# A change to a kernel

A Trainium2 kernel in raw Bass. Each change is traced through the code before it is run; then its result is given, and at the end why.

## The inputs

From the reference program:

~~~python
kernel_name = 'mk_decoder_preln_d2_seqx_r4_f9c74f'
~~~

The reference program's inputs, by name, type and shape:

~~~text
x: float32 [8, 112, 512]
ctx_2048: float32 [8, 375, 512]
pos_BxS2: int32 [8, 375]
itok_BxS_4096_4607: int32 [8, 112]
L0_attn_Wq: float32 [512, 512]
L0_attn_Wk: float32 [512, 512]
L0_attn_Wv: float32 [512, 512]
L0_attn_Wo: float32 [512, 512]
L0_xattn_wq: float32 [512, 512]
L0_xattn_bq: float32 [512]
L0_xattn_wkv: float32 [1024, 512]
L0_xattn_bkv: float32 [1024]
L0_xattn_wp: float32 [512, 512]
L0_xattn_bp: float32 [512]
L0_ffn_ln_w: float32 [512]
L0_ffn_ff_ln_w: float32 [512]
L0_ffn_wq: float32 [512, 2048]
L0_ffn_wk: float32 [512, 512]
L0_ffn_wv: float32 [512, 512]
L0_ffn_wo: float32 [2048, 512]
L0_ffn_wg: float32 [512, 16]
L0_ffn_w1: float32 [16, 512, 512]
L0_ffn_w3: float32 [16, 512, 512]
L0_ffn_w2: float32 [16, 512, 512]
L1_attn_Wq: float32 [512, 512]
L1_attn_bq: float32 [512]
L1_attn_Bq: float32 [16, 512]
L1_attn_Aq: float32 [512, 16]
L1_attn_Wk: float32 [512, 512]
L1_attn_bk: float32 [512]
L1_attn_Bk: float32 [16, 512]
L1_attn_Ak: float32 [512, 16]
L1_attn_Wv: float32 [512, 512]
L1_attn_bv: float32 [512]
L1_attn_Bv: float32 [16, 512]
L1_attn_Av: float32 [512, 16]
L1_attn_Wo: float32 [512, 512]
L1_attn_bo: float32 [512]
L1_attn_Bo: float32 [16, 512]
L1_attn_Ao: float32 [512, 16]
L1_xattn_Wq: float32 [2048, 512]
L1_xattn_Wk: float32 [512, 512]
L1_xattn_Wv: float32 [512, 512]
L1_xattn_Wo: float32 [512, 2048]
L1_xattn_q_norm_w: float32 [128]
L1_xattn_k_norm_w: float32 [128]
L1_ffn_gate_w: float32 [16, 512]
L1_ffn_w1: float32 [16, 704, 512]
L1_ffn_w2: float32 [16, 512, 352]
L1_ffn_shared_w1: float32 [1408, 512]
L1_ffn_shared_w2: float32 [512, 704]
~~~

## The kernel

This version passes the check below. Parts that the changes do not touch are left out, as marked.

~~~python
from contextlib import ExitStack
import numpy as np
import concourse.bass as bass
from concourse import mybir
F32 = mybir.dt.float32
F32R = mybir.dt.float32r
I32 = mybir.dt.int32
U32 = mybir.dt.uint32
BF16 = mybir.dt.bfloat16
ALU = mybir.AluOpType
ACT = mybir.ActivationFunctionType
AX = mybir.AxisListType
B = 8
T = 112
# ... lines 15 to 19 left out
C = 375
# ... lines 21 to 26 left out
class Core:
    def __init__(self, nc, ins, out, ctx):
# ... lines 29 to 35 left out
        self.ident = ctx.enter_context(nc.sbuf_tensor("ident", [128, 128], F32))
# ... lines 37 to 44 left out
class Stage:
    def __init__(self, core, name):
        self.core, self.nc, self.name, self.ctx, self.own_sems = core, core.nc, name, ExitStack(), []
# ... lines 48 to 61 left out
    def sb(self, name, shape, dt=F32):
        return self.ctx.enter_context(self.nc.sbuf_tensor(f"{self.name}_{name}", shape, dt))
    def psum(self, banks=8):
        if self.shared is not None:
            return self.shared.banks(banks)
        return self.ctx.enter_context(self.nc.psum_tensor(f"{self.name}_psum", [128, 8, 512], F32))
# ... lines 68 to 77 left out
class Order:
# ... lines 79 to 84 left out
    def wait(self, value=None):
        self.eng.wait_ge(self.sem, self.base + self.n if value is None else value)
    def turn(self, turn, per_turn, start=0):
        self.base, self.n = turn * per_turn + start, 0
# ... lines 89 to 123 left out
def reuse(eng, sem, value):
    if not isinstance(value, int) or value > 0:
        eng.wait_ge(sem, value)
NO_ITEM = 16.0 * TT + N_ROUTED - 1
def shared_and_route_stage(core, name, w_up, w_down, experts, chunks, to, gate, top_k, routing, h_rows, next_raw, acc, out_done):
    with Stage(core, name) as s:
# ... lines 130 to 145 left out
        E, W = N_ROUTED, routing.n_items
# ... lines 147 to 151 left out
        earlier = s.sb("earlier", [128, E, E])
# ... lines 153 to 156 left out
        before = s.sb("before", [128, 128])
# ... lines 158 to 169 left out
        ps = s.psum()
# ... lines 171 to 182 left out
        items = 2 * n_c
# ... lines 184 to 290 left out
        def _(dve):
# ... lines 292 to 393 left out
            steps = route()
# ... lines 395 to 414 left out
        def _(pe):
# ... lines 416 to 428 left out
            def expert(e):
# ... lines 430 to 441 left out
                for m in range(TT):
                    tok = slice(m * 128, (m + 1) * 128)
                    if m == 0:
                        pe.wait_ge(a_ready, items * e + n_c)
                    if (m + 1) * 128 > HALF and m * 128 <= HALF:
                        pe.wait_ge(a_ready, items * (e + 1))
# ... lines 448 to 457 left out
        self.n_items = (TT * top_k + N_ROUTED - 1 + 1) // 4 * 4 + 2
# ... lines 459 to 488 left out
def routed_expert_stage(core, name, routing, w_up, w_down, chunks, h_rows, acc, raw, next_raw=(), acc_out=None, last_stores=None):
    with Stage(core, name) as s:
        E, W = N_ROUTED, routing.n_items
# ... lines 492 to 515 left out
        ps = s.psum()
# ... lines 517 to 526 left out
        last = acc_out is not None
# ... lines 528 to 826 left out
        self.ps = self.ctx.enter_context(self.nc.psum_tensor(f"{self.name}_psum", [128, 8, 512], F32))
# ... lines 828 to 856 left out
class RopeQkvPart:
    def __init__(self, g, name, half, eps, wq, wk, wv, q_to, k_to, v_to, q_tables, k_tables, tables_from, first, last_stores):
        core, ps = g.core, g.ps
        n_blocks, n_rot, n_items = 6, 5 * TT, 6 * TT
        heads = 256 // half
        R, LR, MM_BANKS, T_BANKS = 3, 3, (0, 1, 2, 3), (4, 5)
# ... lines 863 to 880 left out
        self.steps = n_items + LR + 1
# ... lines 882 to 884 left out
        def heads_of(ap):
            return ap.rearrange("p (h a d) -> p h a d", h=heads, a=2)
# ... lines 887 to 893 left out
        def sync(sp):
# ... lines 895 to 901 left out
            for step in range(self.steps):
# ... lines 903 to 911 left out
        def tensor(pe):
            for step in range(self.steps):
                if step < n_items:
                    n, t = step // TT, step % TT
                    tok = slice(t * 128, (t + 1) * 128)
# ... lines 917 to 926 left out
                if 0 <= i < n_rot:
                    pe.wait_ge(z_ready, i + 1)
                    reuse(pe, t_ready, i - len(T_BANKS) + 1)
                    for c in range(4):
                        last = pe.transpose(ps[:, T_BANKS[i % len(T_BANKS)], c * 128:(c + 1) * 128], z[:, i % R, c * 128:(c + 1) * 128], core.ident[:, :])
                    last.then_inc(z_used, 1)
                yield
        def scalar(act):
            for step in range(self.steps):
                for n, part in splits_at(step):
                    u, ks = n % 2, slice(2 * part, 2 * part + 2)
# ... lines 938 to 957 left out
                if eps is not None and 0 <= i < n_rot:
                    act.wait_ge(z_added, i + 1)
                    act.wait_ge(rstd_done, i + 1)
                    for h in range(heads):
                        cols = slice(h * 2 * half, (h + 1) * 2 * half)
                        last = act.activation(z[:, i % R, cols], z[:, i % R, cols], ACT.Copy, scale=rstd[:, i % R, h:h + 1])
# ... lines 964 to 967 left out
        def vector(dve):
            dve.wait_ge(tables_in, 16 * len(tables_from))
            for step in range(self.steps):
                for n, part in splits_at(step):
                    u, ks = n % 2, slice(2 * part, 2 * part + 2)
                    dve.wait_ge(hi_ready, 2 * (n - 1) + part + 1)
                    dve.tensor_tensor(w_lo[:, u, ks, :], w_raw[:, u, ks, :], w_hi[:, u, ks, :].bitcast(F32), ALU.subtract).then_inc(w_ready, 1)
                if step < n_items:
# ... lines 976 to 981 left out
                    else:
                        r = i % R
                        cos_t, sin_t = (k_tables if i // TT == 4 else q_tables)
                        shape = [128, heads, 2, half]
# ... lines 986 to 988 left out
                        dve.tensor_tensor(heads_of(straight[:, r, :]), heads_of(src), cos_t[:, t, :, :].unsqueeze(1).to_broadcast(shape), ALU.mult)
                        dve.tensor_tensor(heads_of(crossed[:, r, :]), heads_of(src)[:, :, ::-1, :],
                                          sin_t[:, t, :, :].unsqueeze(1).to_broadcast(shape), ALU.mult).then_inc(x_read, 1)
                        if eps is not None:
                            reuse(dve, rstd_done, i - R + 1)
                            dve.tensor_reduce(ss[:, r, :], square[:, r, :].rearrange("p (h d) -> p h d", h=heads), AX.X, ALU.add).then_inc(ss_done, 1)
# ... lines 995 to 997 left out
        def gpsimd(pool):
# ... lines 999 to 1001 left out
            for step in range(self.steps):
                if step < n_rot:
# ... lines 1004 to 1006 left out
                    both = pool.tensor_tensor(z[:, r, :], straight[:, r, :], crossed[:, r, :], ALU.add)
                    if eps is None:
                        both.then_inc(z_ready, 1)
                    else:
                        both.then_inc(z_added, 1)
# ... lines 1012 to 1016 left out
class QkvPart:
    def __init__(self, g, name, weights, q_to, k_to, v_to, banks, biases=None, lora=None, lora_banks=None, rows=None, first=None, others=None, early=None):
        core, ps = g.core, g.ps
# ... lines 1020 to 1053 left out
        self.steps, self.first_half = len(order), 15 + (KC + 2) * int(early is not None)
# ... lines 1055 to 1133 left out
        def vector(dve):
            for kind, i in order:
# ... lines 1136 to 1145 left out
                if kind == "weight":
                    n = i
                    if lora:
                        if ("low_rank", n) not in order:
                            low_rank_low(dve, n)
                        for c in range(KC):
                            bank = lora_banks[c] if n < 3 else banks[c % n_b]
                            dve.wait_ge(lora_done, KC * n + c + 1)
                            dve.wait_ge(raw_in[n % 2], raw_landed(n, KC - 1))
                            dve.scalar_tensor_tensor(w_raw[:, n % 2, c, :], ps[:, bank, :], 0.5, w_raw[:, n % 2, c, :],
# ... lines 1156 to 1168 left out
                bank = banks[i % n_b]
                if n < 2:
                    to, src = stage[:, i % 4, 0:HALF], ps[:, bank, 0:HALF]
# ... lines 1172 to 1175 left out
                elif biases:
                    dve.tensor_tensor(stage[0:T, i % 4, :], ps[0:T, bank, :], b_row[:, :], ALU.add).then_inc(evac, 1)
                else:
                    dve.tensor_copy(stage[0:T, i % 4, :], ps[0:T, bank, :]).then_inc(evac, 1)
                yield
        def tensor(pe):
            seen = set()
            for kind, i in order:
# ... lines 1184 to 1186 left out
                if kind == "part":
                    pe.wait_ge(lora_lo_ready, 1)
                    cols = slice(i * 128, (i + 1) * 128)
# ... lines 1190 to 1193 left out
                if kind == "weight":
                    n = i
                    if lora:
# ... lines 1197 to 1199 left out
                        for c in range(KC):
                            bank = lora_banks[c] if n < 3 else banks[c % n_b]
# ... lines 1202 to 1205 left out
                            cols = slice(c * 128, (c + 1) * 128)
                            products(pe, ps[:, bank, :], lambda k: (lora_hi[:, 0, cols], lora_lo[:, 0, cols]),
# ... lines 1208 to 1215 left out
                for k in range(KC):
                    if n not in seen and n >= skip:
                        pe.wait_ge(w_ready[n], k + 1)
                    if n < 2:
                        tok, cols = slice(half * HALF, (half + 1) * HALF), slice(j * 128, (j + 1) * 128)
                        hi, lo = core.hT_hi[:, k, tok], core.hT_lo[:, k, tok]
                        pairs = ((w_hi[n][:, k, cols], hi), (w_hi[n][:, k, cols], lo), (w_lo[n][:, k, cols], hi))
                    else:
                        b = half * HB + j
                        tok = slice(b * T, (b + 1) * T)
# ... lines 1226 to 1236 left out
class SelfAttentionPart:
    def __init__(self, g, name, dh, made_by, q_at, k_at, v_at, heads, scale, s_banks, t_banks, o_banks, mask=None, mask_op=None, tiles=None):
        core, ps = g.core, g.ps
        group, W = 4, 2
        n_items = heads // group
        n_steps = n_items // W
        row_groups = 128 // dh
        n_kv = heads if dh == 32 else heads // 4
        cq, ck = heads // row_groups, n_kv // row_groups
        RING, LT, LE = 6, 2, 2
        self.n_items, self.steps, self.lead = 2 * n_steps, 2 + 2 * (B * n_steps + LE), 2 * LE
# ... lines 1248 to 1250 left out
        else:
# ... lines 1252 to 1254 left out
            v = g.sb(f"{name}_v", [T, 2, n_kv * (dh + 1) + 128])
        def landed(b):
            return b // 2 + 1 - int(loaded and b % 2 == 0)
        p = g.sb(f"{name}_p", [T, RING, group, T])
        pt = g.sb(f"{name}_pt", [T, W, group, T])
        mask_sb = g.sb(f"{name}_mask", [T, T]) if mask else None
        mx = g.sb(f"{name}_mx", [T, RING, group])
        rinv = g.sb(f"{name}_rinv", [T, 2, group])
        O_RING, per_group = 4, 512 // (group * dh)
        self.o = o = g.sb(f"{name}_o", [T, O_RING, 512])
        self.evacs_per_group, self.o_ring, self.turned = per_group, O_RING, False
        qk_in, v_in = g.sems(f"{name}_qk_in", 2), g.sems(f"{name}_v_in", 2)
        ones_set, mask_in = g.sem(f"{name}_ones_set"), g.sem(f"{name}_mask_in")
        s_done, mask_done, mx_ready, less_ready, exp_done, t_done, pt_ready, pv_done, rinv_ready, o_evac = (
            g.sem(f"{name}_{n}") for n in ("s_done", "mask_done", "mx_ready", "less_ready", "exp_done", "t_done", "pt_ready",
                                           "pv_done", "rinv_ready", "o_evac"))
        self.o_evac, self.o_used = o_evac, None
        n_all = B * n_steps
        N_S, N_T, N_O = len(s_banks), len(t_banks), len(o_banks)
        def rows_of(n):
            r = n % row_groups
            return slice(r * dh, (r + 1) * dh)
        def chunks_of(n, j):
            return (j, j) if dh == 32 else (n // 2 * 4 + j, n // 2)
        def kv_of(n, j):
            return 4 * j + n if dh == 32 else n
        def pair(step, lag=0):
            at = step - lag
            return [(W * at + u, W * at + u - at // n_steps * n_items) for u in range(W)] if 0 <= at < n_all else []
        def sync(sp):
# ... lines 1285 to 1287 left out
            def load_qk(b):
# ... lines 1289 to 1291 left out
                reuse(sp, s_done, (b - 1) * n_items)
                sp.dma_start(q[u], q_at(b).rearrange("(c p) t -> p c t", p=128)).then_inc(qk_in[u], 16)
                sp.dma_start(k[:, u, :, :], k_at(b).rearrange("(c p) t -> p c t", p=128)).then_inc(qk_in[u], 16)
            def load_v(b):
# ... lines 1296 to 1298 left out
                reuse(sp, pv_done, (b - 1) * n_items)
                sp.dma_start(v[:, u, 0:n_kv * (dh + 1)].rearrange("p (h e) -> p h e", e=dh + 1)[:, :, 0:dh],
                             v_at(b).rearrange("t (h d) -> t h d", d=dh)).then_inc(v_in[u], 16)
# ... lines 1302 to 1305 left out
            for step in range(n_all + LE):
                b, n = step // n_steps + 1, step % n_steps
                if b < B and n == 0:
                    load_qk(b)
                if b < B and n == min(2, n_steps - 1):
# ... lines 1311 to 1313 left out
        def gpsimd(pool):
# ... lines 1315 to 1318 left out
            for step in range(n_all + LE):
                for i, n in pair(step) if mask else []:
                    pool.wait_ge(mx_ready, i + 1)
                    pool.tensor_tensor(p[:, i % RING, :, :], p[:, i % RING, :, :], mx[:, i % RING, :].unsqueeze(2).to_broadcast([T, group, T]),
# ... lines 1323 to 1325 left out
        def tensor(pe):
            yield
            yield
            for step in range(n_all + LE):
                for i, n in pair(step, LT):
                    pe.wait_ge(exp_done, i + 1)
                    reuse(pe, pt_ready, i - N_T + 1)
                    for j in range(group):
                        last = pe.transpose(ps[0:T, t_banks[i % N_T], j * T:(j + 1) * T], p[:, i % RING, j, :], core.ident[0:T, 0:T])
                    last.then_inc(t_done, 1)
                both = pair(step)
                if both:
                    b = step // n_steps
                    if step % n_steps == 0:
                        reuse(pe, qk_in[b % 2], 32 * landed(b))
                    reuse(pe, mask_done if mask else less_ready, both[-1][0] - N_S + 1)
                    for j in range(group):
                        for i, n in both:
                            rows, (c_q, c_k) = rows_of(n), chunks_of(n, j)
                            last = pe.matmul(ps[0:T, s_banks[i % N_S], j * T:(j + 1) * T], q[b % 2][rows, c_q, :],
                                             k[rows, b % 2, c_k, :], start=True, stop=True)
                            if j == group - 1:
                                last.then_inc(s_done, 1)
                yield
                for i, n in pair(step, LT):
                    b = i // n_items
                    if n == 0:
                        reuse(pe, v_in[b % 2], 16 * landed(b))
                    pe.wait_ge(pt_ready, i + 1)
                    reuse(pe, o_evac, i - N_O + 1)
                    for j in range(group):
                        first = kv_of(n, j) * (dh + 1)
                        last = pe.matmul(ps[0:T, o_banks[i % N_O], j * 128:(j + 1) * 128], pt[:, i % W, j, :],
                                         v[:, b % 2, first:first + 128], start=True, stop=True)
                    last.then_inc(pv_done, 1)
                yield
        def vector(dve):
            if mask:
                dve.wait_ge(mask_in, 16)
            yield
            yield
            for step in range(n_all + LE):
                for i, n in pair(step):
                    dve.wait_ge(s_done, i + 1)
                    src = ps[0:T, s_banks[i % N_S], 0:group * T].rearrange("p (g s) -> p g s", g=group)
                    reuse(dve, t_done, i - RING + 1)
                    if mask:
                        dve.tensor_tensor(p[:, i % RING, :, :], src, mask_sb[:, :].unsqueeze(1).to_broadcast([T, group, T]),
                                          mask_op).then_inc(mask_done, 1)
                        dve.wait_ge(mask_done, i + 1)
                        src = p[:, i % RING, :, :]
                    dve.tensor_reduce(mx[:, i % RING, :], src, AX.X, ALU.max).then_inc(mx_ready, 1)
                    if not mask:
                        dve.wait_ge(mx_ready, i + 1)
                        dve.tensor_tensor(p[:, i % RING, :, :], src, mx[:, i % RING, :].unsqueeze(2).to_broadcast([T, group, T]),
                                          ALU.subtract).then_inc(less_ready, 1)
                yield
                for i, n in pair(step, LE):
                    unit, part = i // per_group, i % per_group
                    dve.wait_ge(pv_done, i + 1)
                    out = ps[0:T, o_banks[i % N_O], :].rearrange("p (g e) -> p g e", e=128)
                    dve.reciprocal(rinv[:, i % 2, :], out[:, :, dh]).then_inc(rinv_ready, 1)
                    dve.wait_ge(rinv_ready, i + 1)
                    if part == 0:
                        reuse(dve, self.o_used, unit - O_RING + 1)
                    if dh == 32:
                        to = o[:, unit % O_RING, :].rearrange("p (c r d) -> p c r d", r=4, d=dh)[:, :, n, :]
                    else:
                        to = o[:, unit % O_RING, part * group * dh:(part + 1) * group * dh].rearrange("p (h d) -> p h d", h=group)
                    dve.tensor_tensor(to, out[:, :, 0:dh], rinv[:, i % 2, :].unsqueeze(2).to_broadcast([T, group, dh]),
                                      ALU.mult).then_inc(o_evac, 1)
                yield
        def scalar(act):
            yield
            yield
            for step in range(n_all + LE):
                for i, n in pair(step, LT):
                    act.wait_ge(t_done, i + 1)
                    reuse(act, pv_done, i - W + 1)
                    src = ps[0:T, t_banks[i % N_T], 0:group * T].rearrange("p (i t) -> p i t", i=group)
                    act.copy(pt[:, i % W, :, :], src).then_inc(pt_ready, 1)
                yield
                for i, n in pair(step):
                    act.wait_ge(less_ready, i + 1)
                    act.activation(p[:, i % RING, :, :], p[:, i % RING, :, :], ACT.Exp, scale=scale).then_inc(exp_done, 1)
                yield
        g.part(name, sync=sync, gpsimd=gpsimd, tensor=tensor, vector=vector, scalar=scalar)
class CrossAttentionPart:
    def __init__(self, g, name, q_at, k_at, v_at, key_chunks, scale, s_banks, t_banks, o_bank, tiles):
        core, ps = g.core, g.ps
        dh, n_items, W, group = 32, 16, 4, 4
# ... lines 1417 to 1428 stand in the diff
        neg = g.sb(f"{name}_neg", [T, RING])
        mx = g.sb(f"{name}_mx", [T, RING])
        rsum = g.sb(f"{name}_rsum", [T, 2, n_items])
        rinv = g.sb(f"{name}_rinv", [T, 2, n_items])
        by_value = g.sb(f"{name}_by_value", [128, n_groups, T])
        self.o = o = g.sb(f"{name}_o", [T, O_RING, 512])
        qk_in, v_in = g.sems(f"{name}_qk_in", 2), g.sems(f"{name}_v_in", 2)
        s_done, mx_ready, neg_ready, exp_done, t_done, pt_ready, pv_done, o_copied, o_turned, o_evac, rinv_ready = (
            g.sem(f"{name}_{n}") for n in ("s_done", "mx_ready", "neg_ready", "exp_done", "t_done", "pt_ready", "pv_done",
                                           "o_copied", "o_turned", "o_evac", "rinv_ready"))
        self.o_evac, self.o_used = o_evac, None
        n_k = len(k_at(0))
        def rows_of(h):
            r = h % group
            return slice(r * dh, (r + 1) * dh)
        def items(step, lag=0):
            at = step - lag
            return [W * at + u for u in range(W)] if 0 <= at < n_all else []
        def closed(step, lag, per):
            at = step - lag
            return at // per if 0 <= at < n_all and at % per == per - 1 else None
        def sync(sp):
            yield
            def load_qk(b):
                u = b % 2
                reuse(sp, s_done, (b - 1) * n_items)
                sp.dma_start(q[:, u, :, :], q_at(b).rearrange("(c p) t -> p c t", p=128)).then_inc(qk_in[u], 16)
                for cols, src in k_at(b):
                    sp.dma_start(k[:, u, :, cols], src.rearrange("(c p) t -> p c t", p=128)).then_inc(qk_in[u], 16)
            def load_v(b):
                reuse(sp, pv_done, (b - 1) * n_groups)
# ... lines 1460 to 1466 stand in the diff
                if b < B and n == LP:
# ... lines 1468 to 1557 stand in the diff
                    if h == 0:
# ... lines 1559 to 1566 stand in the diff
    def __init__(self, g, name, q_at, k_at, v_at, key_chunks, scale, s_banks, t_banks, o_bank, tiles):
        core, ps = g.core, g.ps
        dh, n_items, W, group = 128, 16, 2, 4
        S, nch = sum(key_chunks), len(key_chunks)
        offs = [sum(key_chunks[:c]) for c in range(nch)]
        n_steps, n_groups = n_items // W, n_items // group
        RING, LT, LP = 3 * W, 2, 2
        LE = LP
        N_S, N_T = len(s_banks), len(t_banks)
        n_all = B * n_steps
        self.steps, self.lead, self.turned = 2 + 2 * (n_all + LE), 2 * LE, True
        q, k, v = tiles
        p = g.sb(f"{name}_p", [T, RING, S])
        pt = g.sb(f"{name}_pt", [128, 2, nch, group, T])
        neg = g.sb(f"{name}_neg", [T, RING, 1])
        mx = g.sb(f"{name}_mx", [T, RING, 1])
        rsum = g.sb(f"{name}_rsum", [T, RING])
        rinv = g.sb(f"{name}_rinv", [T, RING])
        qk_in, v_in = g.sems(f"{name}_qk_in", 2), g.sems(f"{name}_v_in", 2)
        s_done, mx_ready, neg_ready, exp_done, rinv_ready, p_ready, t_done, pt_ready, pv_done = (
            g.sem(f"{name}_{n}") for n in ("s_done", "mx_ready", "neg_ready", "exp_done", "rinv_ready", "p_ready", "t_done",
                                           "pt_ready", "pv_done"))
        self.ot_done, self.o_used = pv_done, None
        n_k = len(k_at(0))
        def items(step, lag=0):
            at = step - lag
            return [W * at + u for u in range(W)] if 0 <= at < n_all else []
        def closed(step, lag, per):
            at = step - lag
            return at // per if 0 <= at < n_all and at % per == per - 1 else None
        def ot_view(i):
            return ps[:, o_bank, 0:group * T].rearrange("p (c t) -> p c t", c=group)
        self.ot_view = ot_view
        def sync(sp):
            yield
            def load_qk(b):
                u = b % 2
                reuse(sp, s_done, (b - 1) * n_items)
                sp.dma_start(q[:, u, :, :], q_at(b).rearrange("(c p) t -> p c t", p=128)).then_inc(qk_in[u], 16)
                for cols, src in k_at(b):
                    sp.dma_start(k[:, u, :, cols], src.rearrange("(c p) t -> p c t", p=128)).then_inc(qk_in[u], 16)
            def load_v(b):
                reuse(sp, pv_done, (b - 1) * n_groups)
                for c, (n, src) in enumerate(zip(key_chunks, v_at(b))):
                    sp.dma_start(v[0:n, b % 2, c, :], src).then_inc(v_in[b % 2], 16)
            yield
            for step in range(n_all + LE):
                b, n = step // n_steps + 1, step % n_steps
                if b < B and n == (1 if b == 1 else 0):
                    load_qk(b)
                if b < B and n == LP:
                    load_v(b)
                yield
                yield
        def gpsimd(pool):
            yield
            yield
            for step in range(n_all + LE):
                for i in items(step, 1):
                    r = i % RING
                    pool.wait_ge(rinv_ready, i // W + 1)
                    pool.tensor_tensor(p[:, r, :], p[:, r, :], rinv[:, r:r + 1].to_broadcast([T, S]), ALU.mult).then_inc(p_ready, 1)
                yield
                yield
        def tensor(pe):
            yield
            yield
            for step in range(n_all + LE):
                for t in items(step, LT):
                    pe.wait_ge(p_ready, t + 1)
                    reuse(pe, pt_ready, t - N_T + 1)
                    for c in range(nch):
                        n = key_chunks[c]
                        last = pe.transpose(ps[0:n, t_banks[t % N_T], c * T:(c + 1) * T], p[:, t % RING, offs[c]:offs[c] + n],
                                            core.ident[0:T, 0:T])
                    last.then_inc(t_done, 1)
                for i in items(step):
                    b, h = i // n_items, i % n_items
                    if h == 0:
                        reuse(pe, qk_in[b % 2], (b + 1) // 2 * 16 * (1 + n_k))
                    reuse(pe, exp_done, i - N_S + 1)
                    pe.matmul(ps[0:T, s_banks[i % N_S], 0:S], q[:, b % 2, h, :],
                              k[:, b % 2, h // group, :], start=True, stop=True).then_inc(s_done, 1)
                yield
                gr = closed(step, LP, group // W)
                if gr is not None:
                    b, j = gr // n_groups, gr % n_groups
                    if j == 0:
                        reuse(pe, v_in[b % 2], (b + 1) // 2 * 16 * nch)
                    pe.wait_ge(pt_ready, (gr + 1) * group)
                    reuse(pe, self.o_used, gr)
                    for c in range(nch):
                        n = key_chunks[c]
                        last = pe.matmul(ps[:, o_bank, 0:group * T], v[0:n, b % 2, c, j * dh:(j + 1) * dh],
                                         pt[0:n, gr % 2, c, :, :].rearrange("p h t -> p (h t)"), start=(c == 0), stop=(c == nch - 1))
                    last.then_inc(pv_done, 1)
                yield
        def vector(dve):
            yield
            yield
            for step in range(n_all + LE):
                before = items(step, 1)
                if before:
                    r = before[0] % RING
                    dve.wait_ge(exp_done, before[-1] + 1)
                    dve.reciprocal(rinv[:, r:r + W], rsum[:, r:r + W]).then_inc(rinv_ready, 1)
                for i in items(step):
                    r = i % RING
                    dve.wait_ge(s_done, i + 1)
                    reuse(dve, exp_done, i - RING + 1)
                    dve.tensor_reduce(mx[:, r, :], ps[0:T, s_banks[i % N_S], 0:S], AX.X, ALU.max).then_inc(mx_ready, 1)
                    dve.wait_ge(mx_ready, i + 1)
                    dve.tensor_scalar(neg[:, r, :], mx[:, r, :], -scale, None, ALU.mult).then_inc(neg_ready, 1)
                yield
                yield
        def scalar(act):
            yield
            yield
            for step in range(n_all + LE):
                for t in items(step, LT):
                    act.wait_ge(t_done, t + 1)
                    reuse(act, pv_done, t // group - 1)
                    src = ps[:, t_banks[t % N_T], 0:nch * T].rearrange("p (i t) -> p i t", i=nch)
                    to = pt[:, t // group % 2, :, t % group, :]
                    same = sum(n == key_chunks[0] for n in key_chunks)
                    act.copy(to[0:key_chunks[0], 0:same, :], src[0:key_chunks[0], 0:same, :])
                    act.copy(to[0:key_chunks[-1], same, :], src[0:key_chunks[-1], same, :]).then_inc(pt_ready, 1)
                yield
                for i in items(step):
                    r = i % RING
                    act.wait_ge(neg_ready, i + 1)
                    reuse(act, t_done, i - RING + 1)
                    act.activation(p[:, r, :], ps[0:T, s_banks[i % N_S], 0:S], ACT.Exp, bias=neg[:, r, :], scale=scale,
                                   accum_out=rsum[:, r:r + 1]).then_inc(exp_done, 1)
                yield
        g.part(name, sync=sync, gpsimd=gpsimd, tensor=tensor, vector=vector, scalar=scalar)
class WeightSplitPart:
    def __init__(self, g, name, src, w_hi, w_lo):
        core = g.core
# ... lines 1706 to 1722 left out
        def vector(dve):
            yield
            for j in range(B):
                cols = slice(j * piece, (j + 1) * piece)
# ... lines 1727 to 1730 left out
class OutNormPart:
    def __init__(self, g, name, attention, n_k, w_hi, w_lo, weights_ready, banks, free=None, bias=None, quantise_in=False, norm="ln",
                 h0=None, rms_w=None, rms_eps=1e-5, rows_to=None, h=None):
        core, ps, x = g.core, g.ps, g.core.x
        turned_in = attention.turned
        o, n_o = (None, 0) if turned_in else (attention.o, attention.o_ring)
# ... lines 1737 to 1759 left out
        vec_in, bias_added, expo_set, oq_ready, t_done, hi_ready, lo_ready, mm_done, h0_added, added, h_ready, ht_done, ht_hi_ready, ht_ready = (
            g.sem(f"{name}_{n}") for n in ("vec_in", "bias_added", "expo_set", "oq_ready", "t_done", "hi_ready", "lo_ready", "mm_done",
# ... lines 1762 to 1764 left out
        self.ht_ready, attention.o_used = ht_ready, (lo_ready if turned_in else oq_ready if quantise_in else t_done)
        o_split = hi_ready if quantise_in else lo_ready
        ot_done = attention.ot_done if turned_in else t_done
# ... lines 1768 to 1773 left out
        self.steps = 1 + (B - 1) * stride + TURN + 1
        self.stride, self.n_g, self.shift = stride, n_g, shift
        def each(eng, phase):
            yield
            for step in range(self.steps - 1):
# ... lines 1779 to 1823 left out
        def vector(dve):
# ... lines 1825 to 1838 left out
            def scale_of(s, src):
                do(dve.tensor_reduce(s[:, 0:1], src, AX.X, ALU.max, apply_absolute_value=True))
                do(dve.tensor_scalar(s[:, 1:2], s[:, 0:1], 1.0 / 127.0, 1e-8, ALU.mult, ALU.max))
                do(dve.reciprocal(s[:, 2:3], s[:, 1:2]))
            def phase(b, at):
# ... lines 1844 to 1846 left out
                if at == TURN:
                    dve.wait_ge(ht_hi_ready, b + 1)
                    tok = slice(b * T, (b + 1) * T)
                    dve.tensor_tensor(core.hT_lo[:, :, tok], t_view, core.hT_hi[:, :, tok].bitcast(F32), ALU.subtract).then_inc(ht_ready, 1)
                if quantise_in and at == 0:
                    src = o[:, b % n_o, :]
                    dve.wait_ge(attention.o_evac, attention_count(b, 0))
                    reuse(dve, t_done, b - 1)
# ... lines 1855 to 1910 left out
        def tensor(pe):
            turned = 0
            yield
            for step in range(self.steps - 1):
# ... lines 1915 to 1933 left out
                for b, at in here:
                    if at == TURN:
# ... lines 1936 to 1940 left out
                        for c in range(4):
                            last = pe.transpose(ps[:, T_BANK, c * T:(c + 1) * T], h[:, b % 2, c * 128:(c + 1) * 128], core.ident[0:T, 0:T])
                        last.then_inc(ht_done, 1)
                        turned += 1
                for b, at in here:
                    if shift <= at < shift + n_g and not turned_in:
# ... lines 1947 to 1953 left out
                        else:
                            pe.wait_ge(attention.o_evac, attention_count(b, k))
                            src = o[:, i % n_o, :]
                        reuse(pe, o_split, i)
                        reuse(pe, ht_ready, turned)
                        for c in range(4):
                            last = pe.transpose(ps[:, T_BANK, c * T:(c + 1) * T], src[:, c * 128:(c + 1) * 128], core.ident[0:T, 0:T])
                        last.then_inc(t_done, 1)
                yield
        def attention_count(b, k):
            return (b * n_g + k + 1) * attention.evacs_per_group
        g.part(name, sync=sync, gpsimd=gpsimd, scalar=scalar, vector=vector, tensor=tensor)
class TablePart:
    def __init__(self, g, name, q_w, k_w, tok_tabs, ctx_tabs):
        core = g.core
        half, W = 64, 8
# ... lines 1970 to 1974 left out
        angle, turns, red, turned = (g.sb(f"{name}_{n}", [128, W, half]) for n in ("angle", "turns", "red", "turned"))
# ... lines 1976 to 1985 left out
        self.steps = sum(n_trig + n_table * len(p[4]) for p in pieces) + 1
        def target(piece, w):
            if piece == 0:
                return [(t, slice(0, 128), tok_tabs[2 * w + t]) for t in range(2)]
            return [(t, rows, ctx_tabs[t][rows, W * (piece - 1):W * piece]) for t in range(2) for rows in (slice(0, 112), slice(112, CT))]
# ... lines 1991 to 2012 left out
        def scalar(act):
            k = 0
            for rows, _, _, cols, weights in pieces:
# ... lines 2016 to 2022 left out
                act.activation(trig[0:rows, 1, 0:cols, :], turned[0:rows, 0:cols, :], ACT.Sin).then_inc(trig_ready, 1)
# ... lines 2024 to 2028 left out
        def vector(dve):
# ... lines 2030 to 2036 left out
            for rows, pos, first, cols, weights in pieces:
# ... lines 2038 to 2041 left out
                do(dve.tensor_tensor(a, f.unsqueeze(2).to_broadcast(shape), inv[0:rows, :].unsqueeze(1).to_broadcast(shape), ALU.mult))
# ... lines 2043 to 2057 left out
                quarter = turned[0:rows, 0:cols, :]
# ... lines 2059 to 2066 left out
                for w in weights:
                    reuse(dve, stored[n % 2], stored_by(n))
                    cos_t, sin_t = (made[0:rows, n % 2, t, 0:cols, :, :] for t in range(2))
                    w0, w1 = (w_rows[w][0:rows, x, :].unsqueeze(1).to_broadcast(shape) for x in range(2))
# ... lines 2071 to 2082 left out
class ContextRopePart:
    def __init__(self, g, name, wk, wv, k_to, v_to, tabs_from, eps, k_banks, v_banks, t_banks, last_stores):
        core, ps = g.core, g.ps
        CP, R, LR, heads, half = C + C % 2, 2, 2, 4, 64
        n_items = B * CCH
# ... lines 2088 to 2095 left out
        ss, ms, rstd = (g.sb(f"{name}_{n}", [CT, R, heads]) for n in ("ss", "ms", "rstd"))
        expo = g.sb(f"{name}_expo", [CT, heads])
# ... lines 2098 to 2105 left out
        self.steps = 1 + n_items + LR
# ... lines 2107 to 2193 left out
        def vector(dve):
# ... lines 2195 to 2201 left out
            for i in range(n_items + LR):
                if i < n_items:
# ... lines 2204 to 2214 left out
                    dve.tensor_reduce(ss[:, r, :], square[:, r, :].rearrange("p (h d) -> p h d", h=heads), AX.X, ALU.add).then_inc(ss_done, 1)
# ... lines 2216 to 2249 left out
        core, ps = g.core, g.ps
        E, W = N_ROUTED, routing.n_items
# ... lines 2252 to 2264 left out
        self.steps, self.place_at = 48, 11
# ... lines 2266 to 2423 left out
        core = g.core
        raw = g.sb(f"{name}_raw", [128, 2, D])
        w_in, hi_ready, self.ready = g.sems(f"{name}_in", 2), g.sem(f"{name}_hi_ready"), g.sem(f"{name}_ready")
        self.steps = 2 + KC
# ... lines 2428 to 2449 left out
        core = g.core
# ... lines 2451 to 2520 left out
        core, ps = g.core, g.ps
# ... lines 2522 to 2526 left out
        self.steps = 8
# ... lines 2528 to 2577 left out
class ContextPart:
    def __init__(self, g, name, wk, wv, k_to, v_to, biases, k_banks, v_banks, last_stores):
        core, ps = g.core, g.ps
        CP = C + C % 2
# ... lines 2582 to 2599 left out
        self.steps = 1 + B * KC
        def values(b, n):
            if b == 0:
                return range(CCH) if n == KC - 1 else ()
            return (n,) if n < CCH else ()
# ... lines 2605 to 2713 left out
class FirstNormPart:
    def __init__(self, g, name, banks, rows=None, late=0, holds=()):
        core, ps, x = g.core, g.ps, g.core.x
# ... lines 2717 to 2725 left out
        made, expo_set, stats_done, mv_done, var_ready, rstd_ready, h_ready, t_done, hi_ready, lo_ready = (
# ... lines 2727 to 2730 left out
        self.steps = 1 + B + 2 + late
# ... lines 2732 to 2750 left out
        def gpsimd(pool):
            if first:
                pool.memset(core.ident[:, :], 0.0).then_inc(made, 1)
# ... lines 2754 to 2763 left out
        def vector(dve):
            def step(b, normed, turned):
                if turned is not None:
                    dve.wait_ge(hi_ready, turned + 1)
                    tok = slice(turned * T, (turned + 1) * T)
                    dve.tensor_tensor(core.hT_lo[:, :, tok], views[turned % len(banks)], core.hT_hi[:, :, tok].bitcast(F32), ALU.subtract).then_inc(lo_ready, 1)
# ... lines 2770 to 2783 left out
        def tensor(pe):
            def step(_, __, normed):
                if normed is not None:
# ... lines 2787 to 2792 left out
                    last.then_inc(t_done, 1)
            yield from each(pe, step)
        def scalar(act):
            if first:
                load(act, range(n_in))
            def step(_, __, normed):
                if normed is not None:
                    act.wait_ge(t_done, normed + 1)
# ... lines 2801 to 2803 left out
class QuantWeightPart:
    def __init__(self, g, name, src, w, wq, space_free, wq_free, hi, bank, bank_free, lo=None, scale=None):
        core, ps = g.core, g.ps
# ... lines 2807 to 2809 left out
        w_in, order_sem, wq_ready, t_done, hi_ready, lo_ready = (
            g.sem(f"{name}_{n}") for n in ("w_in", "order", "wq_ready", "t_done", "hi_ready", "lo_ready"))
        self.done, self.wq_ready, self.t_done = (lo_ready if lo is not None else hi_ready), wq_ready, t_done
        self.steps = 1 + 9 + KC
# ... lines 2814 to 2817 left out
        def vector(dve):
            yield
            dve.wait_ge(w_in, 16)
            dve.tensor_reduce(amax[:, :], w[:, :, :], AX.X, ALU.max, apply_absolute_value=True).then_inc(order_sem, 1)
# ... lines 2822 to 2845 left out
            for k in range(KC):
                if lo is not None:
                    dve.wait_ge(hi_ready, k + 1)
                    dve.tensor_tensor(lo[:, k, :], ps[:, bank, :], hi[:, k, :].bitcast(F32), ALU.subtract).then_inc(lo_ready, 1)
                yield
        def tensor(pe):
# ... lines 2852 to 2855 left out
            for k in range(KC):
# ... lines 2857 to 2859 left out
                last.then_inc(t_done, 1)
                yield
        def scalar(act):
            for _ in range(10):
                yield
            for k in range(KC):
                act.wait_ge(t_done, k + 1)
                act.activation(hi[:, k, :], ps[:, bank, :], ACT.Copy).then_inc(hi_ready, 1)
# ... lines 2868 to 2886 left out
def decoder(nc, ins, out, blocks=range(6), debug_x=None):
    with ExitStack() as ctx:
        core = Core(nc, ins, out, ctx)
# ... lines 2890 to 2907 left out
        if True:
            with ExitStack() as held:
# ... lines 2910 to 2912 left out
                with Segment(core, "front") as g:
# ... lines 2914 to 2917 left out
                    first = QuantWeightPart(g, "w1q", "L0_xattn_wq", w, wq_tmp, lambda sp: sp.wait_ge(c.w_ready[0], KC),
                                            lambda dve: dve.wait_ge(c.w_ready[1], KC), wq, 7,
                                            lambda pe: pe.wait_ge(n.t_free, B), scale=q_scale)
                    second = QuantWeightPart(g, "w1p", "L0_xattn_wp", w, wq_tmp, lambda sp: sp.wait_ge(first.wq_ready, KC),
                                             lambda dve: dve.wait_ge(first.t_done, KC), wp_hi, 7,
# ... lines 2923 to 3125 left out
    half = 32
# ... lines 3127 to 3144 left out
~~~

## The check

Each version is built for the chip and then run in the instruction-level simulator with its race detector on. The run must end, and the outputs must be finite and agree with the reference within bounds. A version can fail by a data race, a semaphore race, a deadlock, NaN or inf, wrong values, a read of memory that it has not written, or a refusal by the build. The simulator fills memory that was never written with NaN and refuses most reads of bytes that still belong to an earlier tile. The race detector takes semaphore waits and drains, with what follows from them, as order. Queue order serves between TensorE's matmuls and transposes, except in the row-tile case below; on another engine it does not order a compute instruction's write after an earlier compute instruction's read, whatever the distance. It also counts as data races, when nothing orders them, two engines on one PSUM bank and 32-partition quadrant, reads included; two matmuls from different row tiles of one tiling mode into one bank and quadrant; and two Pool instructions in which different Q7 cores both read or both write the same 16 partitions, the cores being counted from each operand's start partition. A wait on an engine's compute instruction covers its earlier compute instructions. Most reads of SBUF or PSUM bytes last written under another tensor's name are refused, padding included.

## Change 1, to the kernel above

~~~diff
--- before.py
+++ after.py
@@ -1417,12 +1417,13 @@
         S, nch = sum(key_chunks), len(key_chunks)
         offs = [sum(key_chunks[:c]) for c in range(nch)]
         n_steps, n_groups = n_items // W, n_items // group
-        RING, LT, LP = 2 * W, 1, 2
-        LE, PT = LP + 1, 2 * group
+        HALVES, RING, PT = (slice(0, 2), slice(2, 4)), 2 * W, 2 * group
+        LP = 2
+        LC, LO, LE = LP, LP + 1, LP + 2
         N_S, N_T, O_RING = len(s_banks), len(t_banks), 4
-        PAD = 384
+        TURNED = 384
         n_all = B * n_steps
-        self.steps, self.lead, self.evacs_per_group, self.o_ring, self.turned = 2 + 2 * (n_all + LE), 2 * LE + 1, 1, O_RING, False
+        self.steps, self.lead, self.evacs_per_group, self.o_ring, self.turned = 2 + 2 * (n_all + LE + 1), 2 * LE - 2, 1, O_RING, False
         q, k, v = tiles
         p = g.sb(f"{name}_p", [T, RING, S])
         pt = g.sb(f"{name}_pt", [128, PT, nch, T])
@@ -1460,7 +1461,7 @@
                 for c, (n, src) in enumerate(zip(key_chunks, v_at(b))):
                     sp.dma_start(v[0:n, b % 2, c, :], src).then_inc(v_in[b % 2], 16)
             yield
-            for step in range(n_all + LE):
+            for step in range(n_all + LE + 1):
                 b, n = step // n_steps + 1, step % n_steps
                 if b < B and n == (1 if b == 1 else 0):
                     load_qk(b)
@@ -1468,90 +1469,91 @@
                     load_v(b)
                 yield
                 yield
+        turned_view = ps[0:T, s_banks[0]:s_banks[0] + n_groups, TURNED:512]
         def tensor(pe):
-            yield
-            yield
-            for step in range(n_all + LE):
-                for i in items(step):
+            def scores(step, half):
+                for i in items(step)[half]:
                     b, h = i // n_items, i % n_items
                     if h == 0:
                         reuse(pe, qk_in[b % 2], (b + 1) // 2 * 16 * (1 + n_k))
-                    reuse(pe, exp_done, W * step)
+                    reuse(pe, exp_done, W * (step - 1) + half.stop)
                     pe.matmul(ps[0:T, s_banks[i % N_S], 0:S], q[rows_of(h), b % 2, h // group, :],
                               k[rows_of(h), b % 2, h // group, :], start=True, stop=True).then_inc(s_done, 1)
-                for t in items(step, LT):
+            def turn(step, half):
+                for t in items(step)[half]:
                     pe.wait_ge(exp_done, t + 1)
                     reuse(pe, pt_ready, t - N_T + 1)
-                    if t % W < 3:
-                        pe.matmul(ps[:, t_banks[t % N_T], PAD:512], core.ident[:, :], core.ident[:, 0:512 - PAD], start=True, stop=True)
                     for c in range(nch):
                         n = key_chunks[c]
                         last = pe.transpose(ps[0:n, t_banks[t % N_T], c * T:(c + 1) * T], p[:, t % RING, offs[c]:offs[c] + n],
                                             core.ident[0:T, 0:T])
                     last.then_inc(t_done, 1)
-                yield
-                b = closed(step, LP + 1, n_steps)
+            def turn_back(b):
+                pe.wait_ge(o_copied, b + 1)
+                reuse(pe, o_evac, b)
+                for j in range(n_groups):
+                    last = pe.transpose(turned_view[:, j, :], by_value[:, j, :], core.ident[:, :])
+                last.then_inc(o_turned, 1)
+            def values(gr):
+                b, j = gr // n_groups, gr % n_groups
+                if j == 0:
+                    reuse(pe, v_in[b % 2], (b + 1) // 2 * 16 * nch)
+                    reuse(pe, o_copied, b)
+                pe.wait_ge(pt_ready, (gr + 1) * group)
+                for c in range(nch):
+                    n = key_chunks[c]
+                    for r in range(group):
+                        h = j * group + r
+                        last = pe.matmul(ps[r * dh:(r + 1) * dh, o_bank, j * T:(j + 1) * T], v[0:n, b % 2, c, h * dh:(h + 1) * dh],
+                                         pt[0:n, (gr * group + r) % PT, c, :], start=(c == 0), stop=(c == nch - 1))
+                last.then_inc(pv_done, 1)
+            yield
+            yield
+            for step in range(n_all + LE + 1):
+                scores(step, HALVES[0])
+                turn(step - 2, HALVES[1])
+                yield
+                scores(step, HALVES[1])
+                turn(step - 1, HALVES[0])
+                b = closed(step, LO, n_steps)
                 if b is not None:
-                    pe.wait_ge(o_copied, b + 1)
-                    for j in range(n_groups):
-                        last = pe.transpose(ps[0:T, o_bank, j * 128:(j + 1) * 128], by_value[:, j, :], core.ident[:, :])
-                    last.then_inc(o_turned, 1)
+                    turn_back(b)
                 gr = closed(step, LP, group // W)
                 if gr is not None:
-                    b, j = gr // n_groups, gr % n_groups
-                    if j == 0:
-                        reuse(pe, v_in[b % 2], (b + 1) // 2 * 16 * nch)
-                        reuse(pe, o_evac, b)
-                    pe.wait_ge(pt_ready, (gr + 1) * group)
-                    for c in range(nch):
-                        n = key_chunks[c]
-                        for r in range(group):
-                            h = j * group + r
-                            last = pe.matmul(ps[r * dh:(r + 1) * dh, o_bank, j * T:(j + 1) * T], v[0:n, b % 2, c, h * dh:(h + 1) * dh],
-                                             pt[0:n, (gr * group + r) % PT, c, :], start=(c == 0), stop=(c == nch - 1))
-                    last.then_inc(pv_done, 1)
+                    values(gr)
                 yield
         def vector(dve):
-            yield
-            yield
-            for step in range(n_all + LE):
-                both = items(step)
-                if both:
-                    i, r, bank = both[0], both[0] % RING, s_banks[both[0] % N_S]
-                    reuse(dve, exp_done, i - RING + W)
-                    for u in range(0, W, 2):
-                        dve.wait_ge(s_done, i + W)
-                        dve.tensor_reduce(mx[:, r + u:r + u + 2], ps[0:T, bank + u:bank + u + 2, 0:S], AX.X, ALU.max).then_inc(mx_ready, 1)
-                        dve.wait_ge(mx_ready, (i + u) // 2 + 1)
-                        dve.tensor_scalar(neg[:, r + u:r + u + 2], mx[:, r + u:r + u + 2], -scale, None, ALU.mult).then_inc(neg_ready, 1)
-                b = closed(step, LP + 1, n_steps)
+            def maxima(step, half):
+                pair = items(step)[half]
+                if pair:
+                    i, r = pair[0], pair[0] % RING
+                    reuse(dve, exp_done, i - RING + 2)
+                    dve.wait_ge(s_done, i + 2)
+                    bank = s_banks[i % N_S]
+                    dve.tensor_reduce(mx[:, r:r + 2], ps[0:T, bank:bank + 2, 0:S], AX.X, ALU.max).then_inc(mx_ready, 1)
+                    dve.wait_ge(mx_ready, i // 2 + 1)
+                    dve.tensor_scalar(neg[:, r:r + 2], mx[:, r:r + 2], -scale, None, ALU.mult).then_inc(neg_ready, 1)
+            yield
+            yield
+            for step in range(n_all + LE + 1):
+                maxima(step, HALVES[0])
+                b = closed(step, LE, n_steps)
                 if b is not None:
                     dve.reciprocal(rinv[:, b % 2, :], rsum[:, b % 2, :]).then_inc(rinv_ready, 1)
                     dve.wait_ge(o_turned, b + 1)
                     reuse(dve, self.o_used, b - O_RING + 1)
                     dve.wait_ge(rinv_ready, b + 1)
-                    dve.tensor_tensor(o[:, b % O_RING, :].rearrange("p (h d) -> p h d", d=dh),
-                                      ps[0:T, o_bank, :].rearrange("p (h d) -> p h d", d=dh),
-                                      rinv[:, b % 2, :].unsqueeze(2).to_broadcast([T, n_items, dh]), ALU.mult).then_inc(o_evac, 1)
-                yield
-                yield
-        def copy_turned(act, t):
-            act.wait_ge(t_done, t + 1)
-            reuse(act, pv_done, (t - PT) // group + 1)
-            src = ps[0:key_chunks[0], t_banks[t % N_T], 0:nch * T].rearrange("p (i t) -> p i t", i=nch)
-            act.copy(pt[0:key_chunks[0], t % PT, :, :], src).then_inc(pt_ready, 1)
+                    heads = n_items // n_groups
+                    dve.tensor_tensor(o[:, b % O_RING, :].rearrange("p (j h d) -> p j h d", j=n_groups, d=dh),
+                                      turned_view.rearrange("p j (h d) -> p j h d", d=dh),
+                                      rinv[:, b % 2, :].rearrange("p (j h) -> p j h", h=heads).unsqueeze(3).to_broadcast([T, n_groups, heads, dh]),
+                                      ALU.mult).then_inc(o_evac, 1)
+                yield
+                maxima(step, HALVES[1])
+                yield
         def scalar(act):
-            yield
-            yield
-            for step in range(n_all + LE):
-                for t in items(step, LT)[0:2]:
-                    copy_turned(act, t)
-                b = closed(step, LP + 1, n_steps)
-                if b is not None:
-                    act.wait_ge(pv_done, (b + 1) * n_groups)
-                    act.copy(by_value[:, :, :], ps[:, o_bank, 0:n_groups * T].rearrange("p (j t) -> p j t", j=n_groups)).then_inc(o_copied, 1)
-                yield
-                for i in items(step):
+            def exponentials(step, half):
+                for i in items(step)[half]:
                     b, h, r = i // n_items, i % n_items, i % RING
                     act.wait_ge(neg_ready, i // 2 + 1)
                     reuse(act, t_done, i - RING + 1)
@@ -1559,8 +1561,24 @@
                         reuse(act, o_evac, b - 1)
                     act.activation(p[:, r, :], ps[0:T, s_banks[i % N_S], 0:S], ACT.Exp, bias=neg[:, r:r + 1], scale=scale,
                                    accum_out=rsum[:, b % 2, h:h + 1]).then_inc(exp_done, 1)
-                for t in items(step, LT)[2:]:
-                    copy_turned(act, t)
+            def copy_turned(step, half):
+                for t in items(step)[half]:
+                    act.wait_ge(t_done, t + 1)
+                    reuse(act, pv_done, (t - PT) // group + 1)
+                    src = ps[0:key_chunks[0], t_banks[t % N_T], 0:nch * T].rearrange("p (i t) -> p i t", i=nch)
+                    act.copy(pt[0:key_chunks[0], t % PT, :, :], src).then_inc(pt_ready, 1)
+            yield
+            yield
+            for step in range(n_all + LE + 1):
+                exponentials(step, HALVES[0])
+                copy_turned(step - 1, HALVES[0])
+                yield
+                exponentials(step, HALVES[1])
+                b = closed(step, LC, n_steps)
+                if b is not None:
+                    act.wait_ge(pv_done, (b + 1) * n_groups)
+                    act.copy(by_value[:, :, :], ps[:, o_bank, 0:n_groups * T].rearrange("p (j t) -> p j t", j=n_groups)).then_inc(o_copied, 1)
+                copy_turned(step - 1, HALVES[1])
                 yield
         g.part(name, sync=sync, tensor=tensor, vector=vector, scalar=scalar)
 class JointAttentionPart:
~~~

### Trace

1. The hunks, in order.
 - Constants: `HALVES`, `PT = 2 * group` (8), `LC, LO, LE = 2, 3, 4`, and `TURNED = 384` in place of `PAD`; `self.steps` and `self.lead` change.
 - `sync`: one more trip.
 - `turned_view = ps[0:T, s_banks[0]:s_banks[0] + n_groups, TURNED:512]`: a new target in four score banks.
 - `tensor`: `scores`, `turn`, `turn_back` and `values`; the padding matmul is removed.
 - `vector`: `maxima` per half; the evacuation reads `turned_view`, and the multiply has a four-dimensional shape.
 - `scalar`: `exponentials` and `copy_turned` per half, with `o_copied` at lag LC.

2. Constants. `n_items, W, group` are 16, 4, 4, so `n_steps` = 4, `n_groups` = 4 and `n_all` = 32. RING is 8 and PT is 8, as before. The last evacuation is at `closed(step, 4, 4)` = 7, which gives step 35. The loops run over `range(37)`, so it is reached. `self.steps` = 2 + 2*37 matches two yields per trip plus two at the start.

3. Bank assignment. The `s_banks` argument is in omitted lines. `maxima` reads `bank:bank + 2` and `turned_view` spans `s_banks[0]` to `s_banks[0] + 3`, so the score banks are consecutive. The wait `W * (step - 1) + half.stop` asks for the exponentials of the same half one step earlier, which fits `N_S` = 4. Call the banks S0 to S3; items 4s to 4s+3 land in S0 to S3 respectively. Old scores fill columns 0:S, and S must not pass 384 for the view to hold; C = 375 fits that.

4. Does a later score matmul destroy turned data? `start=True` clears written-bits over the bank, not data. The turned columns hold their bytes until read, so values survive.

5. Deadlock, first batch.
 - At PE step 5 the first half issues scores 20 and 21 (needs `exp_done` 18), then `turn(3, HALVES[1])` for items 14 and 15.
 - ACT, at step 4 second half, waits for those in `copy_turned(3, HALVES[1])`. ACT has already issued exponentials 16 to 19, so PE can get there.
 - PE step 5 second half issues scores 22 and 23 (needs `exp_done` 20), turns 16 and 17, then `values(3)` with `pt_ready` >= 16, met by ACT step 4.
 - ACT step 5 second half then waits `pv_done` >= 4, met by `values(3)`, and copies, giving `o_copied` = 1.
 - PE step 6 calls `turn_back(0)`, giving `o_turned` = 1; `values(4)` follows it. DVE step 7 evacuates.
 - ACT item 32 (step 8) wants `o_evac` >= 1, given at DVE step 7.
 No cycle appears within this part. The interleaving with `OutNormPart` under the new `lead` depends on lines left out.

6. Buffers p, pt and the o bank. Item t rewrites p slot t % 8 after `t_done` >= t - 7. pt slot t % 8 for t = 16 waits `pv_done` >= 3, so group 2 is finished, which is enough. The o bank is rewritten by `values(4)` after `o_copied` >= 1, so the ACT read is over. `by_value` is rewritten by ACT at step 9: the copy waits `pv_done` >= 8, and `values(4)` onward follow `turn_back(0)` on PE, so the old reads are covered. `rsum` and `rinv` use slots by b % 2, with the `o_evac` wait guarding the second reuse. These close.

7. Operand legality. `by_value[:, j, :]` is [128, 112]; its transpose into [112, 128] fits `turned_view[:, j, :]`, with `core.ident` at 128 by 128. Each transpose stays inside one bank. The multiply shape is [T, 4, 4, 32], one partition dim and three free dims, the same count as the RoPE operands; only one tensor input is in PSUM. The removed padding matmul wrote columns 384:512 of a transpose bank, and the copy reads only 0:nch*T, so no reader loses its writer.

8. Who else is on S0 to S3 when `turn_back` writes them? At PE step 6, second half, the order is:
 `scores(step, HALVES[1])`: items 26 and 27 into S2 and S3.
 `turn(step - 1, HALVES[0])`: items 20 and 21.
 `turn_back(b)` with b = closed(6, 3, 4) = 0: four transposes into columns 384:512 of S0, S1, S2, S3.
 DVE at step 6 second half runs `maxima(6, HALVES[1])`: `dve.wait_ge(s_done, i + 2)` = 28, then a `tensor_reduce` over banks S2 and S3, columns 0:S. ACT then runs exponentials 26 and 27 on the same banks.
 Is there a wait in `turn_back` that follows those reads?
 - `o_copied` >= 1 comes from ACT at step 5, after exponentials 22 and 23. That covers nothing of step 6.
 - `reuse(pe, o_evac, 0)` is skipped for b = 0.
 - `turn(5, ...)` waits `exp_done` >= 21 and 22 and `pt_ready` up to 22 - N_T. Even with N_T = 1 that is 21, given by ACT after exponentials 24 and 25. Items 26 and 27 come later on ACT.
 - `scores(6, HALVES[1])` waited for `exp_done` >= 24, again step 5.
 So the DVE read of S2 and S3 is released by scores 26 and 27, while PE goes on to write the same banks and the same partitions 0:112 with nothing ordering the two. Different columns do not help: the Trainium skill's PSUM page makes a collision by bank and 32-partition quadrant, disjoint columns included.

9. The evacuation. At DVE step 7 first half, after `maxima(7, HALVES[0])`, the multiply reads all four banks. ACT's exponentials 28 and 29 read S0 and S1, released by `neg_ready` from that same `maxima`. PE's `scores(7, HALVES[1])` writes S2 and S3 after `exp_done` >= 28, which does not wait for this multiply. Both pair with the DVE read without order, reads against reads included. This is a second conflict of the same kind.

10. Could the last batch alone be safe? At b = 7 `turn_back` is at step 34, where `items(34)` is empty, so no scores compete. Batches 0 to 6 still have them.

11. Weighing. Slots, lags and waits inside the part are consistent, values would be intact by address, and the operands look legal. What stays open is bank sharing: `turn_back(0)` against `maxima(6, HALVES[1])` on S2 and S3 has no semaphore path and holds for any N_T. The evacuation at step 7 repeats it with ACT and PE. The check counts two engines on one bank and quadrant as a data race, so a data race is forecast, first met at the first batch's turn back.

Verdict before the run: it fails with a data race (chance of passing: 4 in 100).

### Result

The version failed with a data race.

~~~text
PsumBankConflict: PSUM bank conflict (core 0): PE WRITE(cross1_psum) and the earlier DVE READ(cross1_psum) both use PSUM bank 0, partitions 0-31, and nothing orders them: the earlier instruction is DVE instruction #430 and engine PE is only synchronized with DVE instructions through #429.
Prior Instruction I-3970 : DVE TensorReduce wait:S[cross1_a_s_done]>=26 out=[dt.float32@cross1_a_mx_set:[[8, 112], [1, 2]]] in=[dt.float32@cross1_psum_set:[[4096, 112], [512, 2], [1, 375]]] op=AluOpType.max axis=AxisListType.X  update:S[cross1_a_mx_ready]++1
Current Instruction I-5625 :  PE Matmult wait:S[cross1_a_o_copied]>=1 out=[dt.float32@cross1_psum_set+384:[[4096, 112], [1, 128]]] in=[dt.float32@ident_set:[[128, 128], [1, 128]], dt.float32@cross1_a_by_value_set:[[448, 128], [1, 112]]] start_tensor_calc=True stop_tensor_calc=True is_transpose=True tile_size=(128, 128) tile_position=(0, 0) 
~~~

## Trying a fix

Trace steps 8 and 9 found this bank conflict. The run meets it one half earlier: DVE #430, released at `s_done` 26, reads bank 0 for items 24 and 25, while `turn_back(0)` waits only for `o_copied` 1. The turn back and its evacuation need exclusive possession of all four banks.

~~~diff
--- before.py
+++ after.py
@@ -1491,4 +1491,5 @@
             def turn_back(b):
                 pe.wait_ge(o_copied, b + 1)
+                pe.wait_ge(exp_done, W * min((b + 1) * n_steps + LO, n_all))
                 reuse(pe, o_evac, b)
                 for j in range(n_groups):
@@ -1511,4 +1512,5 @@
             yield
             for step in range(n_all + LE + 1):
+                reuse(pe, o_evac, (step - LO) // n_steps)
                 scores(step, HALVES[0])
                 turn(step - 2, HALVES[1])
@@ -1538,8 +1540,10 @@
             for step in range(n_all + LE + 1):
                 maxima(step, HALVES[0])
-                b = closed(step, LE, n_steps)
+                yield
+                maxima(step, HALVES[1])
+                b = closed(step, LO, n_steps)
                 if b is not None:
+                    dve.wait_ge(o_turned, b + 1)
                     dve.reciprocal(rinv[:, b % 2, :], rsum[:, b % 2, :]).then_inc(rinv_ready, 1)
-                    dve.wait_ge(o_turned, b + 1)
                     reuse(dve, self.o_used, b - O_RING + 1)
                     dve.wait_ge(rinv_ready, b + 1)
@@ -1549,6 +1553,4 @@
                                       rinv[:, b % 2, :].rearrange("p (j h) -> p j h", h=heads).unsqueeze(3).to_broadcast([T, n_groups, heads, dh]),
                                       ALU.mult).then_inc(o_evac, 1)
-                yield
-                maxima(step, HALVES[1])
                 yield
         def scalar(act):
~~~

`exp_done` 28 ends every step-6 score read before `turn_back(0)`; step-7 scores wait for `o_evac` 1. Evacuation moves before `maxima(7, HALVES[0])`, avoiding a cycle. For batch 7 the count is capped at 128, and waiting on `o_turned` before the reciprocal also orders `rsum`. Inside the part the waits close; the main risk is a deadlock with left-out `OutNormPart` phases, or a fault hidden behind the first one. Chance of passing: 75 in 100.

The patched version passed the check.

The run confirms the order around all four score banks in the simulator; the patched version was not run on a chip. The patch cures the fault and keeps `turned_view`, giving up the overlap of turn back and evacuation with neighbouring scores. The swapped `o_turned` wait also orders the last batch's `rsum`, but no hunk was tested alone. The forecast's deadlock risk guessed at left-out `OutNormPart` lines; no deadlock appeared.

## Why change 1 failed

Two engines on one bank and 32-partition quadrant need an order, whatever the columns: the check states this. The Trainium skill's PSUM page says the same of silicon (`PSUM_COLLISION`), so an overlap would harm a chip. Before the change the transposes that turn the result back wrote `o_bank`: `o_copied` covered its ACT read, `o_turned` released the multiply, and the next batch's value matmuls waited for `o_evac`. No turned data lay in the score banks.

The trace in hindsight. Step 8 decided it: nothing `turn_back(0)` waits for covers the step 6 maxima. It named the second half on S2 and S3, where the run stopped at the first half. The S2 and S3 pair was not reached.

Step 1 has a false count: `sync` goes from `range(35)` to `range(37)`, two more trips and not one, because `LE` itself also rises from 3 to 4. Nothing later rests on it, and step 2 has the 37 right.

Step 6 is incomplete on `rsum`. For the last batch the DVE waits printed in `CrossAttentionPart` before the reciprocal end with `maxima(31, HALVES[1])`: it asks for `exp_done` 120 itself, and its wait for `s_done` 128 reaches `exp_done` 124 through the wait in `scores(31, HALVES[1])`, which is still short of 128. The kernel before the change has the same gap and passed, so left-out lines likely order it. The patched version waits for `o_turned` first.

The result settles that S is 375, below 384, and that the `pt_ready` wait did not cover items 24 and 25. Step 7's statement on the columns read rests on `key_chunks`, which is not printed. Step 9's conflict at the evacuation was not reached in the failing version. The patched version still evacuates from the score banks, but the next scores wait for `o_evac`.

To carry over. When a result is moved into spare columns of PSUM banks that other engines still read, check that the new write is ordered after the other engines' latest accesses to each bank and 32-partition quadrant that it writes, and that the next access there by an engine other than the result's reader is ordered after that reader, because disjoint columns do not separate accesses in one bank and quadrant.
